# A change to a kernel

A Trainium2 kernel in raw Bass. Each change is traced through the code before it is run; then its result is given, and at the end why.

## The inputs

From the reference program:

~~~python
kernel_name = 'mk_gps_d1_gnn_r8_e2f42a'
~~~

The reference program's inputs, by name, type and shape:

~~~text
x: float32 [6250, 256]
src: int32 [200000]
dst: int32 [200000]
L0_gnn_W0: float32 [256, 256]
L0_gnn_b0: float32 [256]
L0_gnn_g0: float32 [256]
L0_gnn_beta0: float32 [256]
L0_gnn_W1: float32 [256, 256]
L0_gnn_b1: float32 [256]
L0_gnn_g1: float32 [256]
L0_gnn_beta1: float32 [256]
L0_mix_w_qkv: float32 [1536, 256]
L0_mix_w_out: float32 [256, 512]
L0_mix_b_out: float32 [256]
L0_ffn_Wr: float32 [256, 8]
L0_ffn_br: float32 [8]
L0_ffn_W1: float32 [8, 256, 512]
L0_ffn_b1: float32 [8, 512]
L0_ffn_W2: float32 [8, 512, 256]
L0_ffn_b2: float32 [8, 256]
L0_ffn_gamma: float32 [256]
L0_ffn_beta: float32 [256]
~~~

## The kernel

This version passes the check below. Parts that the changes do not touch are left out, as marked.

~~~python
from contextlib import ExitStack
import concourse.bass as bass
from concourse import mybir
F32 = mybir.dt.float32
F16 = mybir.dt.float16
I32 = mybir.dt.int32
I16 = mybir.dt.int16
U16 = mybir.dt.uint16
ALU = mybir.AluOpType
ACT = mybir.ActivationFunctionType
AX = mybir.AxisListType
P = 128
N = 6250
E = 200000
D = 256
DC = D // P
NT = 50
LAST = N // P
BLK = LAST + 1
NB = BLK + 1
EC = 1568
PAD_NODE = BLK * P
NCH = 1616
TW = 1632
GB = 8
SB = 16
SEGS = (64, 160, 576, 768)
SC = max(SEGS)
HB = NB // 2
NP = NT // 2
AW = D + 1
RW = 2 * D + 2
HEADS, DH = 8, 64
PAIRS = HEADS // 2
INNER = HEADS * DH
NE, F = 8, 512
FJ = 2 * F // P
EPS = 1e-5
X_SCALE = 2048.0
CAP = float(-(-N * 5 // (4 * NE)))
assert (E + (NB - 1) * (P - 1)) // P <= NCH and NCH % (2 * GB) == 0 and EC % (2 * SB) == 0
assert E <= P * EC and (E + (NB - 1) * (P - 1)) // P + -(-(P * EC - E) // P) <= TW
assert sum(SEGS) == EC and all(c % (2 * SB) == 0 for c in SEGS)
class Chain:
    def __init__(self, eng, sem):
        self.eng, self.sem, self.n, self.at = eng, sem, 0, 0
    def link(self, ins):
        ins.then_inc(self.sem, 1)
        self.n += 1
        self.eng.wait_ge(self.sem, self.at + self.n)
        if not isinstance(self.at, int):
            self.eng.nop(nofuse=True)
    def loop(self, count, links, body):
        first = self.n
        with self.eng.Fori(0, count) as i:
            self.at = i * links
            body(i)
            assert self.n - first == links, self.n - first
        self.at, self.n = 0, first + count * links
def pairs(eng, body):
    for p in range(2):
        body(p, p)
    with eng.Fori(1, (NP - 3) // 2) as i:
        for b in range(2):
            body(i * 2 + b, b)
    for p in range(NP - 3, NP):
        body(p, p % 2)
def gps_layer(nc, x, src, dst, w0, b0, g0, be0, w1, b1, g1, be1, wq, wkv, wo, bo,
              wr, br, fw1, fb1, fw2, fb2, ga, be, out):
    ctx = ExitStack()
    with ctx:
        def sb(name, shape, dt=F32):
            return ctx.enter_context(nc.sbuf_tensor(name, shape, dt))
        def sem(name):
            return ctx.enter_context(nc.semaphore(name))
        sorted_edges = nc.dram_tensor("sorted_edges", [P * TW, 1], I32, kind="Internal").ap()
        table = [nc.dram_tensor(f"table{n}", [NT * P, 2 * D], F16, kind="Internal").ap() for n in range(2)]
        xs = sb("xs", [P, NT * D])
        xn = sb("xn", [P, NT * D])
        agg = sb("agg", [P, NT * AW])
# ... lines 81 to 92 left out
        small = sb("small", [P, 320])
# ... lines 94 to 102 left out
        unscale_c = sb("unscale_c", [P, 2])
        fsc = sb("ffn_scales", [P, 8])
        aggi = agg[:, :].bitcast(I32)
        aggh = agg[:, :].bitcast(F16)
        e_src, e_dst = aggi[:, 0:EC], aggi[:, EC:2 * EC]
        e_pos, e_addr = agg[:, 2 * EC:3 * EC], aggi[:, 2 * EC:3 * EC]
        e_val = e_src
        e_blk = aggh[:, 6 * EC:7 * EC]
        e_mask = aggh[:, 7 * EC:8 * EC]
        e_scan = agg[:, 4 * EC:4 * EC + SC]
        m0 = 4 * EC + SC
        wkv_s = agg[:, m0:m0 + 2048]
        wq_s = agg[:, m0 + 2048:m0 + 3072]
        wo_s = agg[:, m0 + 3072:m0 + 4096]
        kv = agg[:, m0 + 4096:m0 + 5120]
        assert m0 + 5120 <= NT * AW
        ringf = ring[:, :, :, :].rearrange("p a b c -> p (a b c)").bitcast(F32)
        kv_sq = ringf[:, 0:1024]
        m_s = ringf[:, 1024:2048]
        dots_s = ringf[:, 2048:2560]
        zeros = ringf[:, 2560:3072]
        e_zero = ringf[:, 3072:3072 + SC // 2].bitcast(F16)
        e_sign = kv.bitcast(F16)[:, 0:EC]
        tri = ringf[:, 3456:3584]
        g_s = big[:, 0:512]
        gw = [big[:, 512:1024], big[:, 1024:1536]]
        gvec = [(big[:, 1536:1792], big[:, 1792:2048]), (big[:, 2048:2304], big[:, 2304:2560])]
        fw1_in, fw2_in = ringf[:, 0:2048], ringf[:, 2048:4096]
        w1p = big[:, 0:2048].bitcast(F16).rearrange("p (h c) -> p h c", h=2)
        w2p = big[:, 2048:4096].bitcast(F16).rearrange("p (h c) -> p h c", h=2)
        xfp = aggh.rearrange("p (t c) -> p t c", c=2 * AW)
        hid = [edst[:, n * 512:(n + 1) * 512].bitcast(F32) for n in range(2)]
        hp = ringf[:, 0:2048].bitcast(F16).rearrange("p (s h c) -> p s h c", s=4, h=2)
        fw_all = agg[:, 4 * EC + SC:4 * EC + SC + 4096]
        brow = [big[:, 2560:2816], big[:, 2816:3072]]
        b2two = xT[:, :, :].rearrange("p a b -> p (a b)")
        borow, b2row = big[0:1, 3072:3328], b2two[:, 0:D]
        stage = [big[:, 3328:3840], big[:, 0:512]]
        xTp = [xT[:, :, :].rearrange("p a b -> p (a b)"), ringf[:, 0:2 * D]]
        sel_f = sel[:, :, :, :].rearrange("p a b c -> p (a b c)").bitcast(F32)
        gab, beb = sel_f[:, 0:D], sel_f[:, D:2 * D]
        cnt = small[:, 0:NB]
        iota_b = small[:, 50:100]
        base = small[:, 100:150]
        nhalf = small[:, 150:200]
# ... lines 148 to 155 left out
        mean_s = ringf[:, 0:D]
        bank = [ctx.enter_context(nc.psum_tensor(f"bank{n}", [P, 512], F32)) for n in range(8)]
        def split(b):
            return sel[:, b, :, :].rearrange("p k c -> p (k c)").rearrange("p (t h d) -> p t h d", t=2, h=2)
        def two(ap):
            return ap.rearrange("p (t d) -> p t d", t=2)
        def both(ap):
            return ap.unsqueeze(1).to_broadcast([P, 2, D])
        def tile(buf, t, n=1):
            return buf[:, bass.ds(t * D, n * D)]
        s_edges, s_w, s_wmix, s_tabinit = sem("edges_in"), sem("weights_in"), sem("mix_weights_in"), sem("table_init")
        s_x = [sem(f"x_in{n}") for n in range(5)]
        s_const = sem("constants")
        s_pre = sem("pool_steps")
        s_cnt, s_tot, s_tot2, s_blkc, s_blkp = (sem("counts_ready"), sem("totals_ready"), sem("ends_column"),
                                                sem("chunk_compare"), sem("chunk_blocks"))
        s_endc, s_blkm = sem("block_ends"), sem("chunk_blocks_product")
        s_ci, s_sc = sem("chunk_iota"), sem("table_scales")
        s_rank = sem("segment_ranked")
        s_cin, s_sgn = sem("count_inputs"), sem("sign_sums")
        s_sidx = sem("scatter_indices")
        s_scat = [sem("scatter_even"), sem("scatter_odd")]
        s_back, s_tab = sem("sorted_back"), [[sem(f"table{l}_{p}_written") for p in ("even", "odd")] for l in range(2)]
        s_dve = sem("dve_chain")
        s_act = sem("act_chain")
        block = ctx.enter_context(nc.Block())
        s_sq1, s_rs1, s_nrm = sem("ln1_var"), sem("ln1_std"), sem("ln1_done")
        s_hi = [sem("table0_high"), sem("table1_high")]
        s_lo = [sem("table0_low"), sem("table1_low")]
        s_wc = sem("kv_weights_centred")
        s_mst, s_mtp, s_mxT, s_kvp, s_kvc, s_kvq, s_kvr, s_kvs, s_kn, s_dots = (
            sem("mix_staged"), sem("mix_transposed"), sem("mix_xT"), sem("kv_product"), sem("kv_copied"), sem("kv_squares"),
            sem("kv_var"), sem("kv_std"), sem("k_scaled"), sem("dots_added"))
        s_dd, s_mp, s_mc, s_gp, s_gc = (sem("dots_diag"), sem("m_product"), sem("m_copied"),
                                        sem("g_product"), sem("g_copied"))
        s_ost = sem("mixout_staged")
        s_otp, s_oxT, s_op, s_oa = sem("mixout_transposed"), sem("mixout_xT"), sem("mixout_product"), sem("mixout_added")
# ... lines 193 to 225 left out
        FN_GROUPS = LAST // 4
        assert LAST % 4 == 0
        @block.sync
        def _(sp):
            sp.dma_start(e_src, src).then_inc(s_edges, 16)
            sp.dma_start(e_dst, dst).then_inc(s_edges, 16)
            for n in range(5):
                w = NT // 5 * P
# ... lines 234 to 238 left out
            for l, (w, g, b, r) in enumerate(((w0, g0, be0, b0), (w1, g1, be1, b1))):
                sp.dma_start(gw[l].rearrange("p (c e) -> p c e", c=DC), w.rearrange("(c p) e -> p c e", p=P)).then_inc(s_w, 16)
                sp.dma_start(gvec[l][0], g.to_broadcast([P, D])).then_inc(s_w, 16)
                sp.dma_start(gvec[l][1], b.to_broadcast([P, D])).then_inc(s_w, 16)
                sp.dma_start(brow[l], r.to_broadcast([P, D])).then_inc(s_w, 16)
            sp.dma_start(borow, bo).then_inc(s_w, 16)
            sp.dma_start(wr_s[:, :].rearrange("p (c e) -> p c e", c=DC), wr.rearrange("(c p) e -> p c e", p=P)).then_inc(s_w, 16)
            sp.dma_start(br_s[:, :], br).then_inc(s_w, 16)
            def write_pair(l, p, b):
                sp.wait_ge(s_lo[l], p + 1)
                sp.dma_start(table[l][bass.ds(p * 2 * P, 2 * P), :].rearrange("(t p) c -> p t c", p=P),
                             sel[:, b, :, :].rearrange("p k c -> p (k c)").rearrange("p (t c) -> p t c", t=2)).then_inc(s_tab[l][b], 16)
            def write_table(l):
                with sp.Fori(0, NP // 2) as i:
                    for b in range(2):
                        write_pair(l, i * 2 + b, b)
                write_pair(l, NP - 1, 0)
            write_table(0)
            for n in range(4):
                if n == 0:
                    sp.wait_ge(s_oa, NP)
                else:
                    sp.wait_ge(s_wred, n)
# ... lines 262 to 271 left out
            for b in range(2):
                sp.wait_ge(s_scat[b], EC // 2 * 16)
            sp.dma_start(edst[:, :], sorted_edges.rearrange("(p c) o -> p (c o)", p=P)).then_inc(s_back, 16)
            write_table(1)
            sp.wait_ge(s_added[1], NCH + 4)
            sp.dma_start(gab, ga.to_broadcast([P, D])).then_inc(s_fvec, 16)
            sp.dma_start(beb, be.to_broadcast([P, D])).then_inc(s_fvec, 16)
            sp.wait_ge(s_pick, 1)
            _, chosen = nc.values_load_multi_w_load_instructions(small[0:1, 64:66].bitcast(I32), engines=(mybir.EngineType.SP,),
                                                                 min_val=0, max_val=NE - 1)
            for k, v in enumerate(chosen):
                sp.dma_start(fw1_in[:, k * 1024:(k + 1) * 1024].rearrange("p (c f) -> p c f", c=DC),
                             fw1[bass.ds(v, 1), :, :].rearrange("o (c p) f -> p (o c) f", p=P)).then_inc(s_fw1, 16)
                sp.dma_start(small[:, 80 + 4 * k:84 + 4 * k], fb1[bass.ds(v, 1), :, :].rearrange("o p c -> p (o c)")).then_inc(s_fw1, 16)
            for k, v in enumerate(chosen):
                sp.dma_start(fw2_in[:, k * 1024:(k + 1) * 1024].rearrange("p (c f) -> p c f", c=F // P),
                             fw2[bass.ds(v, 1), :, :].rearrange("o (c p) f -> p (o c) f", p=P)).then_inc(s_fw2, 16)
                sp.dma_start(b2two[:, k * D:(k + 1) * D], fb2[bass.ds(v, 1), :].to_broadcast([P, D])).then_inc(s_fw2, 16)
            with sp.Fori(0, FN_GROUPS) as g:
                sp.wait_ge(s_out, g + 1)
                sp.dma_start(out[bass.ds(g * 4 * P, 4 * P), :].rearrange("(t p) d -> p t d", p=P),
                             tile(xn, g * 4, 4).rearrange("p (t d) -> p t d", d=D)).then_inc(s_fdma, 16)
            sp.wait_ge(s_out, FN_GROUPS + 1)
            sp.dma_start(out[LAST * P:LAST * P + P, :], xn[:, LAST * D:LAST * D + D]).then_inc(s_fdma, 16)
            sp.wait_ge(s_fdma, 16 * (FN_GROUPS + 1))
        @block.gpsimd
        def _(pool):
            ch = Chain(pool, s_pre)
            pool.memset(small[:, :], 0.0).then_inc(s_const, 1)
            pool.wait_ge(s_const, 1)
            pool.iota(iota_b, [[1, NB]], base=0, channel_multiplier=0, allow_small_or_imprecise_dtypes=True).then_inc(s_const, 1)
            pool.memset(ones[:, :], 1.0).then_inc(s_const, 1)
            pool.iota(iota_p[:, :], [[1, P]], base=0, channel_multiplier=0, allow_small_or_imprecise_dtypes=True).then_inc(s_const, 1)
            ch.link(pool.memset(tri, 1.0))
            ch.link(pool.memset(ident[:, :], 0.0))
            ch.link(pool.memset(valid[:, :], 1.0))
            pool.affine_select(out=tri, in_=tri, compare_op=ALU.is_gt, fill=0.0, base=0,
                               pattern=[[1, P]], channel_multiplier=-1).then_inc(s_const, 1)
            pool.affine_select(out=ident[:, :], in_=ident[:, :], compare_op=ALU.not_equal, fill=1.0, base=0,
                               pattern=[[-1, P]], channel_multiplier=1).then_inc(s_const, 1)
            pool.affine_select(out=valid[:, :], in_=valid[:, :], compare_op=ALU.is_ge, fill=0.0, base=N - LAST * P - 1,
                               pattern=[[0, 1]], channel_multiplier=-1).then_inc(s_const, 1)
            pool.memset(eps_c[:, :], EPS).then_inc(s_const, 1)
            ch.link(pool.iota(edst[:, :], [[0, TW // 48], [1, 48]], base=0, channel_multiplier=48))
            ch.link(pool.tensor_scalar(edst[:, :], edst[:, :], 256.0, 128.0, op0=ALU.mult, op1=ALU.add))
            pool.dma_start(sorted_edges.rearrange("(p c) o -> p (c o)", p=P), edst[:, :]).then_inc(s_tabinit, 16)
            pool.iota(e_cmp, [[1, TW]], base=0, channel_multiplier=0, allow_small_or_imprecise_dtypes=True).then_inc(s_ci, 1)
            pool.wait_ge(s_tabinit, 16)
            def scatters(i, v):
                for b in range(2):
                    col = (i * 2 + b) * SB
                    if v:
                        pool.wait_ge(s_scat[b], i * (SB * 16))
                        pool.nop(nofuse=True)
                    pool.tensor_copy(idx_ring[:, b, :], e_addr[:, bass.ds(col, SB)]).then_inc(s_sidx, 1)
                    pool.tensor_copy(val_ring[:, b, :], e_val[:, bass.ds(col, SB)]).then_inc(s_sidx, 1)
                    pool.wait_ge(s_sidx, i * 4 + 2 * b + 2)
                    pool.nop(nofuse=True)
# ... lines 330 to 333 left out
            for n, cols in enumerate(SEGS):
                pool.wait_ge(s_rank, n + 1)
                if n == 0:
                    scatters(0, False)
# ... lines 338 to 342 left out
            for l in range(2):
                for b in range(2):
                    pool.wait_ge(s_tab[l][b], (NP + 1 - b) // 2 * 16)
                with pool.Fori(0, NCH // (2 * GB)) as i:
                    for b in range(2):
                        pool.wait_ge(s_gidx[l], i * 2 + b + 1)
                        pool.nop(nofuse=True)
                        for k in range(GB):
                            pool.indirect_dma_start(ring[:, b, k, 0:2 * D], None, table[l],
                                                    bass.IndirectOffsetOnAxis(ap=idx_ring[:, b, k:k + 1], axis=0)).then_inc(s_gath[l][b], 16)
                if l == 0:
                    pool.wait_ge(s_z[0], NP)
                    pool.memset(agg[:, :], 0.0).then_inc(s_zero, 1)
                with pool.Fori(0, NP) as p:
# ... lines 357 to 360 left out
            def xf_stage(p, b):
                pool.wait_ge(s_xf, p + 1)
                if not isinstance(p, int) or p >= 2:
                    pool.wait_ge(s_ft, p - 1)
                pool.nop(nofuse=True)
                pool.tensor_copy(stage[b], tile(xn, p * 2, 2)).then_inc(s_xc, 1)
            pairs(pool, xf_stage)
            pool.wait_ge(s_fvec, 32)
            with pool.Fori(0, NP) as p:
                pool.tensor_tensor(two(tile(xs, p * 2, 2)), two(tile(xs, p * 2, 2)), both(beb), op=ALU.add).then_inc(s_resb, 1)
            pool.wait_ge(s_xc, NP)
            pool.wait_ge(s_b2, 1)
            with pool.Fori(0, NP) as p:
                pool.tensor_tensor(two(tile(xn, p * 2, 2)), two(tile(xn, p * 2, 2)), both(b2row), op=ALU.add).then_inc(s_xfb, 1)
        @block.scalar
        def _(act):
            ch = Chain(act, s_act)
            act.wait_ge(s_const, 8)
            act.wait_ge(s_cin, 1)
            with act.Fori(0, (NB - HB) // 5) as i:
                for k in range(5):
                    b = i * 5 + k + HB
                    act.activation(e_sign, e_blk, ACT.Sign, bias=nhalf[:, bass.ds(b, 1)],
                                   accum_out=small[:, bass.ds(b + 200, 1)]).then_inc(s_act, 1)
                    act.wait_ge(s_act, i * 5 + k + 1)
                    act.nop(nofuse=True)
            act.sem_inc(s_sgn, 1)
            act.wait_ge(s_sq1, 1)
            act.activation(rstd[:, :], var_all, ACT.Sqrt, bias=eps_c[:, :]).then_inc(s_rs1, 1)
            def table_high(l, p, b):
                if not isinstance(p, int) or p >= 2:
                    act.wait_ge(s_tab[l][b], (p - b) * 8)
                    act.nop(nofuse=True)
                act.activation(split(b)[:, :, 0, :], two(tile(xn, p * 2, 2)), ACT.Copy,
                               scale=scale_c[:, l:l + 1]).then_inc(s_hi[l], 1)
            def first_high(p, b):
                act.wait_ge(s_nrm, p + 1)
                act.nop(nofuse=True)
                table_high(0, p, b)
            act.wait_ge(s_sc, 1)
            pairs(act, first_high)
            with act.Fori(0, NT) as t:
                act.activation(stage[0][:, 0:D], tile(xn, t), ACT.Copy).then_inc(s_mst, 1)
                act.wait_ge(s_mtp, t + 1)
                act.nop(nofuse=True)
# ... lines 406 to 408 left out
                act.activation(kv[:, 0:512], bank[0][:, :], ACT.Copy)
                act.activation(kv[:, 512:1024], bank[1][:, :], ACT.Copy).then_inc(s_kvc, 1)
                act.wait_ge(s_kvc, t + 1)
                act.nop(nofuse=True)
                act.activation(kv_sq, kv, ACT.Square).then_inc(s_kvq, 1)
                act.wait_ge(s_kvr, t + 1)
                act.nop(nofuse=True)
# ... lines 416 to 422 left out
            def mixout(p, b):
                act.activation(stage[0], tile(xn, p * 2, 2), ACT.Copy).then_inc(s_ost, 1)
                act.wait_ge(s_otp, p + 1)
                act.nop(nofuse=True)
                act.activation(xTp[b], bank[4 + b][:, :], ACT.Copy).then_inc(s_oxT, 1)
            pairs(act, mixout)
            for l in range(2):
                with act.Fori(0, NCH // (2 * GB)) as i:
                    for b in range(2):
                        act.wait_ge(s_chunk[l], (i * 2 + b + 1) * GB)
                        act.nop(nofuse=True)
                        act.activation(idx_ring[:, b, 0:GB], edst[:, bass.ds((i * 2 + b) * GB, GB)], ACT.Copy).then_inc(s_gidx[l], 1)
                def zT(p, b):
                    act.wait_ge(s_zt[l], p + 1)
                    if not isinstance(p, int) or p >= 2:
                        act.wait_ge(s_h[l], p - 1)
                    act.nop(nofuse=True)
                    act.activation(xTp[b], bank[4 + b][:, :], ACT.Copy).then_inc(s_zc[l], 1)
                pairs(act, zT)
                act.wait_ge(s_var[l], 1)
                act.activation(rstd[:, :], var_all, ACT.Sqrt, bias=eps_c[:, :]).then_inc(s_std[l], 1)
                def silu(p, b):
                    act.wait_ge(s_gb[l], p + 1)
                    act.nop(nofuse=True)
                    act.activation(tile(xn, p * 2, 2), tile(xn, p * 2, 2), ACT.Silu).then_inc(s_y[l], 1)
                    if l == 0:
                        act.wait_ge(s_y[0], p + 1)
                        act.nop(nofuse=True)
                        table_high(1, p, b)
                act.wait_ge(s_sc, 2)
                pairs(act, silu)
            act.wait_ge(s_var[2], 1)
            act.activation(rstd[:, :], var_all, ACT.Sqrt, bias=eps_c[:, :]).then_inc(s_std[2], 1)
            def xfT(p, b):
                act.wait_ge(s_ft, p + 1)
                act.nop(nofuse=True)
                act.activation(xfp[:, bass.ds(p * 2, 2), 0:D], two(bank[4 + b][:, :]), ACT.Copy, scale=X_SCALE).then_inc(s_fc, 1)
            pairs(act, xfT)
            for n in range(3):
# ... lines 462 to 471 left out
            def gelus(g, nt, before):
                w = nt * P
                for j in range(FJ):
# ... lines 475 to 479 left out
                    act.activation(hid[j % 2][:, 0:w], bank[4 + j % 4][:, 0:w], ACT.Gelu,
                                   bias=small[:, 80 + j:81 + j], scale=fsc[:, 3:4]).then_inc(s_gelu, 1)
                    act.wait_ge(s_gelu, n + 1)
                    if j == 3 and (not isinstance(g, int) or g > 0):
# ... lines 484 to 490 left out
            def std(g):
                act.wait_ge(s_fvar, g + 1)
                act.nop(nofuse=True)
                act.activation(small[:, 24:28], small[:, 20:24], ACT.Sqrt, bias=eps_c[:, :]).then_inc(s_fstd, 1)
            gelus(0, 4, False)
            with act.Fori(1, FN_GROUPS) as g:
# ... lines 497 to 500 left out
        def _(pe):
# ... lines 502 to 505 left out
            mm(bank[1][:, 0:NB], ones[:, :], cnt, start=True, stop=True)
            mm(bank[2][0:NB, 0:1], cnt, ones[:, 0:1], start=True, stop=True).then_inc(s_tot, 1)
            pe.wait_ge(s_tot2, 1)
            mm(bank[3][0:BLK, 0:1], tri[0:BLK, 0:BLK], small[0:BLK, 301:302], start=True, stop=False)
# ... lines 510 to 549 left out
            def transposes(stage_b, out_bank):
                for q in range(2 * DC):
                    m = pe.transpose(out_bank[:, q * P:(q + 1) * P], stage_b[:, q * P:(q + 1) * P], ident[:, :])
                return m
            def mixout(p, b):
                pe.wait_ge(s_ost, p + 1)
                transposes(stage[0], bank[4 + b]).then_inc(s_otp, 1)
                pe.wait_ge(s_oxT, p + 1)
                if not isinstance(p, int) or p >= 2:
                    pe.wait_ge(s_oa, p - 1)
                for q in range(2):
                    for c in range(DC):
                        mm(bank[b][:, q * D:(q + 1) * D], xTp[b][:, (q * DC + c) * P:(q * DC + c + 1) * P],
                           g_s[:, c * D:(c + 1) * D], start=c == 0, stop=False)
                    m = mm(bank[b][:, q * D:(q + 1) * D], ones[0:1, :], borow, start=False, stop=True)
                m.then_inc(s_op, 1)
            pairs(pe, mixout)
            pe.wait_ge(s_wred, 5)
            pe.wait_ge(s_oa, NP)
            for n in range(3):
                m = mm(bank[6][0:1, n * P:(n + 1) * P], small[:, 44 + n:45 + n], ident[:, :], start=True, stop=True)
# ... lines 571 to 573 left out
            for l in range(2):
# ... lines 575 to 577 left out
                if l == 0:
                    pe.wait_ge(s_oa, NP)
                with pe.Fori(0, NCH // (2 * GB)) as i:
                    for b in range(2):
# ... lines 582 to 589 left out
                def z_transposes(p, b):
                    pe.wait_ge(s_z[l], p + 1)
                    transposes(stage[b], bank[4 + b]).then_inc(s_zt[l], 1)
                def product(p, b):
                    if not isinstance(p, int) or p + 1 < NP:
                        z_transposes(p + 1, 1 - b)
                    pe.wait_ge(s_zc[l], p + 1)
                    if not isinstance(p, int) or p >= 2:
                        pe.wait_ge(s_hc[l], p - 1)
                    for q in range(2):
                        for c in range(DC):
                            m = mm(bank[6 + b][:, q * D:(q + 1) * D], xTp[b][:, (q * DC + c) * P:(q * DC + c + 1) * P],
                                   gw[l][:, c * D:(c + 1) * D], start=c == 0, stop=c == DC - 1)
                    m.then_inc(s_h[l], 1)
# ... lines 604 to 623 left out
            PARTS = ((0, 0), (0, 1), (1, 0))
            pe.wait_ge(s_w1l, 2)
            pe.wait_ge(s_fl, NP)
            def ups(g, j, nt):
                k, jj = j // 4, j % 4
                n = g * FJ + j
                if not isinstance(g, int) or n >= 4:
                    pe.wait_ge(s_gelu, n - 3)
                for c in range(DC):
                    w = k * 1024 + c * 512 + jj * P
                    for a, b in PARTS:
                        m = mm(bank[4 + j % 4][:, 0:nt * P], w1p[:, a, w:w + P],
                               xfp[:, bass.ds(g * 4, nt), b * D + c * P:b * D + (c + 1) * P],
                               start=c == a == b == 0, stop=c == DC - 1 and a == 1)
                m.then_inc(s_up, 1)
# ... lines 639 to 652 left out
            def experts(g, nt, after):
                for j in range(FJ):
                    if j + 2 < FJ:
                        ups(g, j + 2, nt)
                    elif after:
                        ups(g + 1, j + 2 - FJ, after)
                    downs(g, j, nt)
            ups(0, 0, 4)
            ups(0, 1, 4)
            experts(0, 4, 4)
            with pe.Fori(1, FN_GROUPS - 1) as g:
                experts(g, 4, 4)
            experts(FN_GROUPS - 1, 4, 1)
            experts(FN_GROUPS, 1, 0)
        @block.vector
        def _(dve):
            ch = Chain(dve, s_dve)
            link = ch.link
            dve.wait_ge(s_const, 8)
            dve.wait_ge(s_edges, 32)
            link(dve.tensor_scalar(e_addr, e_src, 7, None, op0=ALU.arith_shift_right))
            link(dve.tensor_copy(e_blk, e_addr))
            link(dve.tensor_scalar(e_src, e_src, P - 1, None, op0=ALU.bitwise_and))
            link(dve.scalar_tensor_tensor(e_val, e_dst, 256.0, e_src, op0=ALU.mult, op1=ALU.add))
            link(dve.memset(e_zero, 0.0))
            link(dve.tensor_scalar(nhalf, iota_b, -1.0, 0.5, op0=ALU.mult, op1=ALU.add))
            dve.sem_inc(s_cin, 1)
            def count(i):
                for k in range(5):
                    b = i * 5 + k
                    link(dve.tensor_scalar(e_mask, e_blk, iota_b[:, bass.ds(b, 1)], 0.0, op0=ALU.is_equal, op1=ALU.add,
                                           accum_out=cnt[:, bass.ds(b, 1)]))
            ch.loop(HB // 5, 5, count)
            link(dve.memset(small[:, NB + 200:NB + 201], -float(EC)))
            dve.wait_ge(s_sgn, 1)
            link(dve.tensor_tensor(cnt[:, HB:NB], small[:, HB + 200:NB + 200], small[:, HB + 201:NB + 201], op=ALU.subtract))
            dve.tensor_scalar(cnt[:, HB:NB], cnt[:, HB:NB], 0.5, None, op0=ALU.mult).then_inc(s_cnt, 1)
            dve.wait_ge(s_tot, 1)
            link(dve.tensor_scalar(tmpi, bank[1][:, 0:NB], float(P - 1), None, op0=ALU.add))
            link(dve.tensor_scalar(tmpi, tmpi, 7, None, op0=ALU.arith_shift_right))
            link(dve.tensor_copy(tmp, tmpi))
            link(dve.tensor_tensor_scan(cend, tmp, e_zero[:, 0:NB], 0.0, op0=ALU.add, op1=ALU.add))
            link(dve.tensor_sub(tmp, cend, tmp))
            link(dve.scalar_tensor_tensor(base, tmp, float(P), bank[0][:, 0:NB], op0=ALU.mult, op1=ALU.add))
            link(dve.tensor_scalar(base, base, -1.0, None, op0=ALU.add))
            link(dve.tensor_scalar(tmpi[0:NB, 0:1], bank[2][0:NB, 0:1], float(P - 1), None, op0=ALU.add))
            link(dve.tensor_scalar(tmpi[0:NB, 0:1], tmpi[0:NB, 0:1], 7, None, op0=ALU.arith_shift_right))
            dve.tensor_copy(small[0:NB, 301:302], tmpi[0:NB, 0:1]).then_inc(s_tot2, 1)
            for n, width in enumerate(SEGS):
                cols = slice(sum(SEGS[:n]), sum(SEGS[:n + 1]))
                scan = e_scan[:, 0:width]
                mask = e_mask[:, 0:width]
                def rank(i):
                    for k in range(5):
                        b = i * 5 + k
                        link(dve.tensor_scalar(mask, e_blk[:, cols], iota_b[:, bass.ds(b, 1)], None, op0=ALU.is_equal))
                        link(dve.tensor_tensor_scan(scan, mask, e_zero[:, 0:width], base[:, bass.ds(b, 1)], op0=ALU.add, op1=ALU.add))
                        dve.tensor_copy(base[:, bass.ds(b, 1)], scan[:, width - 1:width])
                        link(dve.copy_predicated(e_pos[:, cols], mask.bitcast(U16), scan))
                ch.loop(NB // 5, 15, rank)
                ip = e_addr[:, cols]
                link(dve.tensor_copy(ip, e_pos[:, cols]))
                link(dve.tensor_scalar(scan.bitcast(I32), ip, 7, None, op0=ALU.arith_shift_right))
                link(dve.tensor_scalar(ip, ip, P - 1, None, op0=ALU.bitwise_and))
                dve.scalar_tensor_tensor(ip, ip, float(TW), scan.bitcast(I32), op0=ALU.mult, op1=ALU.add).then_inc(s_rank, 1)
                dve.wait_ge(s_rank, n + 1)
            dve.wait_ge(s_endc, 1)
            link(dve.tensor_copy(small[0:BLK, 302:303], bank[3][0:BLK, 0:1]))
            dve.wait_ge(s_ci, 1)
            dve.tensor_scalar(e_cmp, e_cmp, small[0:BLK, 302:303], None, op0=ALU.is_ge).then_inc(s_blkc, 1)
            dve.wait_ge(s_blkm, 1)
            for n in range(4):
                w = TW // 4
                ins = dve.tensor_copy(blk_row[0:1, n * w:(n + 1) * w], bank[n][0:1, 0:w])
            ins.then_inc(s_blkp, 1)
            def stat_tile(buf, t):
                return dve.bn_stats(stats[:, bass.ds(t * 6, 6)], tile(buf, t))
            def variances(ready):
                sv = stats[:, :].rearrange("p (t c) -> p t c", c=6)
                link(dve.tensor_tensor(mean_all, sv[:, :, 1], sv[:, :, 4], op=ALU.add))
                link(dve.tensor_scalar(mean_all, mean_all, 0.5, None, op0=ALU.mult))
                link(dve.tensor_tensor(nmr[:, :], sv[:, :, 1], sv[:, :, 4], op=ALU.subtract))
                link(dve.tensor_tensor(nmr[:, :], nmr[:, :], nmr[:, :], op=ALU.mult))
                link(dve.tensor_tensor(var_all, sv[:, :, 2], sv[:, :, 5], op=ALU.add))
                link(dve.tensor_scalar(nmr[:, :], nmr[:, :], 0.25, None, op0=ALU.mult))
                dve.scalar_tensor_tensor(var_all, var_all, 1.0 / D, nmr[:, :], op0=ALU.mult, op1=ALU.add).then_inc(ready, 1)
            def finish_stats(std, value, signal=True):
                dve.wait_ge(std, value)
                link(dve.reciprocal(rstd[:, :], rstd[:, :]))
                ins = dve.scalar_tensor_tensor(nmr[:, :], mean_all, -1.0, rstd[:, :], op0=ALU.mult, op1=ALU.mult)
                if signal:
                    ins.then_inc(s_nmr, 1)
                else:
                    link(ins)
# ... lines 747 to 754 left out
            def table_low(l, p, b):
                dve.wait_ge(s_hi[l], p + 1)
                dve.nop(nofuse=True)
                dve.scalar_tensor_tensor(split(b)[:, :, 1, :], two(tile(xn, p * 2, 2)), scale_c[:, l:l + 1],
                                         split(b)[:, :, 0, :], op0=ALU.mult, op1=ALU.subtract).then_inc(s_lo[l], 1)
            def norm_pair(p):
                for q in range(2):
                    t = p * 2 + q
                    ins = dve.tensor_scalar(tile(xn, t), tile(xs, t), rstd[:, bass.ds(t, 1)], nmr[:, bass.ds(t, 1)],
                                            op0=ALU.mult, op1=ALU.add)
                return ins
            def first(p, b):
                if isinstance(p, int) and p == 0:
                    norm_pair(0).then_inc(s_nrm, 1)
                if not isinstance(p, int) or p + 1 < NP:
                    norm_pair(p + 1).then_inc(s_nrm, 1)
                table_low(0, p, b)
# ... lines 772 to 775 left out
            link(dve.tensor_scalar(small[:, 0:32], small[:, 0:32], -1.0 / DH, None, op0=ALU.mult))
            dve.tensor_tensor(wg, wg, small[:, 0:32].unsqueeze(2).to_broadcast([P, 32, DH]), op=ALU.add).then_inc(s_wc, 1)
            dve.memset(zeros, 0.0).then_inc(s_wc, 1)
            link(dve.memset(dots_s, 0.0))
            def kv_tile(t):
                dve.wait_ge(s_kvq, t + 1)
                dve.nop(nofuse=True)
                link(dve.tensor_reduce(small[:, 0:16], kv_sq.rearrange("p (g e) -> p g e", e=DH), axis=AX.X, op=ALU.add))
                link(dve.tensor_scalar(small[:, 0:16], small[:, 0:16], 1.0 / DH, EPS, op0=ALU.mult, op1=ALU.add))
                dve.tensor_tensor(small[:, 16:24], small[:, 0:8], small[:, 8:16], op=ALU.mult).then_inc(s_kvr, 1)
                dve.wait_ge(s_kvs, t + 1)
                dve.nop(nofuse=True)
                link(dve.reciprocal(small[:, 32:40], small[:, 24:32]))
                kg = kv[:, 0:512].rearrange("p (g e) -> p g e", e=DH)
                dve.tensor_tensor(kg, kg, small[:, 32:40].unsqueeze(2).to_broadcast([P, 8, DH]), op=ALU.mult).then_inc(s_kn, 1)
            ch.loop(NT, 3, kv_tile)
            dve.wait_ge(s_dots, NT + 1)
            for h in range(2):
# ... lines 794 to 796 left out
                if h == 0:
                    link(ins)
            ins.then_inc(s_dd, 1)
            with dve.Fori(0, NP // 2) as i:
                for b in range(2):
# ... lines 802 to 804 left out
                    dve.tensor_tensor(tile(xs, p * 2, 2), tile(xs, p * 2, 2), bank[b][:, :], op=ALU.add).then_inc(s_oa, 1)
            dve.wait_ge(s_op, NP)
            dve.tensor_tensor(tile(xs, NT - 2, 2), tile(xs, NT - 2, 2), bank[0][:, :], op=ALU.add).then_inc(s_oa, 1)
            dve.wait_ge(s_w, 16 * 11)
# ... lines 809 to 824 left out
            for n in range(4):
                dve.wait_ge(s_wmax, 16 * (n + 1))
                dve.tensor_reduce(small[:, 304 + n:305 + n], fw_all, axis=AX.X, op=ALU.max, apply_absolute_value=True).then_inc(s_wred, 1)
            dve.wait_ge(s_wmax, 16 * 5)
            link(dve.tensor_reduce(small[:, 46:47], fw_all[:, 0:NE * F // P], axis=AX.X, op=ALU.max, apply_absolute_value=True))
# ... lines 830 to 851 left out
            for l in range(2):
                def selectors(i, b):
                    dve.wait_ge(s_chunk[l], (i * 2 + b + 1) * GB)
                    dve.nop(nofuse=True)
                    dve.tensor_tensor(sel[:, b, :, :], iota_p[:, :].unsqueeze(1).to_broadcast([P, GB, P]),
                                      esrc[:, bass.ds((i * 2 + b) * GB, GB)].unsqueeze(2).to_broadcast([P, GB, P]),
                                      op=ALU.is_equal).then_inc(s_sel[l][b], 1)
                for b in range(2):
                    dve.wait_ge(s_tab[l][b], (NP + 1 - b) // 2 * 16)
                for b in range(2):
                    selectors(0, b)
# ... lines 863 to 876 left out
                            part = agg[:, bass.ds(where[k] * AW, AW)]
                            dve.tensor_tensor(part, part, bank[k % 4][:, 0:AW], op=ALU.add).then_inc(s_added[l], 1)
                        selectors(i + 1, b)
                dve.wait_ge(s_added[l], NCH + 4)
                u = small[:, 0:NT]
                link(dve.tensor_scalar(u, aggv[:, :, D], 1.0, None, op0=ALU.max))
                link(dve.reciprocal(u, u))
                link(dve.tensor_scalar(u, u, unscale_c[:, l:l + 1], None, op0=ALU.mult))
                def z_pair(p, b):
                    if not isinstance(p, int) or p >= 2:
                        dve.wait_ge(s_zt[l], p - 1)
                        dve.nop(nofuse=True)
                    for q in range(2):
                        t = p * 2 + q
                        ins = dve.scalar_tensor_tensor(stage[b][:, q * D:(q + 1) * D], agg[:, bass.ds(t * AW, D)],
                                                       small[:, bass.ds(t, 1)], tile(xn, t), op0=ALU.mult, op1=ALU.add)
                    ins.then_inc(s_z[l], 1)
                def h_pair(p, b):
                    dve.wait_ge(s_h[l], p + 1)
                    dve.nop(nofuse=True)
                    dve.tensor_tensor(two(tile(xn, p * 2, 2)), two(bank[6 + b][:, :]), both(brow[l]), op=ALU.add).then_inc(s_hc[l], 1)
                    if not isinstance(p, int) or p + 2 < NP:
                        z_pair(p + 2, b)
                    dve.wait_ge(s_hc[l], p + 1)
                    dve.nop(nofuse=True)
                    for q in range(2):
                        stat_tile(xn, p * 2 + q).then_inc(s_st[l], 1)
                z_pair(0, 0)
                z_pair(1, 1)
                pairs(dve, h_pair)
                dve.wait_ge(s_st[l], NT)
                variances(s_var[l])
                finish_stats(s_std[l], 1, False)
                if l == 0:
                    link(dve.memset(ring[:, :, :, 2 * D:2 * D + 1], 1.0))
                def scaled(p):
                    for q in range(2):
                        t = p * 2 + q
                        ins = dve.scalar_tensor_tensor(tile(xn, t), tile(xn, t), rstd[:, bass.ds(t, 1)], gvec[l][0],
                                                       op0=ALU.mult, op1=ALU.mult)
                    ins.then_inc(s_nr[l], 1)
                def emit(p, b):
                    if not isinstance(p, int) or p + 2 < NP:
# ... lines 920 to 922 left out
                    else:
                        dve.wait_ge(s_y[1], p + 1)
                        dve.nop(nofuse=True)
                        dve.tensor_tensor(tile(xs, p * 2, 2), tile(xs, p * 2, 2), tile(xn, p * 2, 2), op=ALU.add).then_inc(s_res, 1)
                        dve.wait_ge(s_res, p + 1)
                        dve.nop(nofuse=True)
# ... lines 929 to 936 left out
            def xfT_low(p, b):
                if not isinstance(p, int) or p + 2 < NP:
                    norm_pair(p + 2).then_inc(s_xf, 1)
                dve.wait_ge(s_fc, p + 1)
                dve.nop(nofuse=True)
                dve.scalar_tensor_tensor(xfp[:, bass.ds(p * 2, 2), D:2 * D], two(bank[4 + b][:, :]), X_SCALE,
                                         xfp[:, bass.ds(p * 2, 2), 0:D], op0=ALU.mult, op1=ALU.subtract).then_inc(s_fl, 1)
            norm_pair(0).then_inc(s_xf, 1)
            norm_pair(1).then_inc(s_xf, 1)
            pairs(dve, xfT_low)
            dve.wait_ge(s_mean, 1)
            for c in range(DC):
                ins = dve.tensor_scalar(mean_s[:, c * P:(c + 1) * P], ones[:, :], bank[c][:, 0:1], 1.0 / N, op0=ALU.mult, op1=ALU.mult)
            ins.then_inc(s_mb, 1)
            w8, e8, c8, o8, p8 = (small[:, 8 * n:8 * n + 8] for n in (0, 1, 2, 3, 4))
            one = small[:, 60:61]
            def softmax(src_ap, dst_ap, n):
                link(dve.tensor_reduce(one, src_ap, axis=AX.X, op=ALU.max))
                dve.tensor_scalar(w8, src_ap, one, None, op0=ALU.subtract).then_inc(s_exin, 1)
                dve.wait_ge(s_ex, n)
                dve.nop(nofuse=True)
                link(dve.tensor_reduce(one, e8, axis=AX.X, op=ALU.add))
                link(dve.reciprocal(one, one))
                link(dve.tensor_scalar(dst_ap, e8, one, None, op0=ALU.mult))
# ... lines 961 to 991 left out
            for k in range(2):
                cols = slice(k * 1024, (k + 1) * 1024)
                dve.tensor_scalar(fw2_in[:, cols], fw2_in[:, cols], tw[k], fsc[:, 1:2], op0=ALU.mult, op1=ALU.mult).then_inc(s_w2t, 1)
            for k in range(2):
                cols = slice(k * 1024, (k + 1) * 1024)
                dve.wait_ge(s_w2h, k + 1)
                dve.tensor_tensor(w2p[:, 1, cols], fw2_in[:, cols], w2p[:, 0, cols], op=ALU.subtract).then_inc(s_w2l, 1)
            link(dve.tensor_scalar(b2two[:, D:2 * D], b2two[:, D:2 * D], tw[1], None, op0=ALU.mult))
            dve.scalar_tensor_tensor(b2row, b2row, tw[0], b2two[:, D:2 * D], op0=ALU.mult, op1=ALU.add).then_inc(s_b2, 1)
            def add_outputs(g, nt):
                dve.wait_ge(s_xfb, g * 2 + min(nt, 2))
                for q in range(nt):
                    t = g * 4 + q
                    dve.wait_ge(s_outp, t + 1)
                    dve.nop(nofuse=True)
                    dve.scalar_tensor_tensor(tile(xn, t), bank[q][:, 0:D], fsc[:, 4:5], tile(xn, t),
                                             op0=ALU.mult, op1=ALU.add).then_inc(s_fo, 1)
            def out_stats(g, nt):
                dve.wait_ge(s_fo, g * 4 + nt)
                dve.nop(nofuse=True)
                for q in range(nt):
                    ins = dve.bn_stats(stats[:, q * 6:q * 6 + 6], tile(xn, g * 4 + q))
                link(ins)
                for q in range(nt):
                    ins = dve.bn_aggr(mv[:, q * 2:q * 2 + 2], stats[:, q * 6:q * 6 + 6])
                link(ins)
                dve.tensor_copy(small[:, 20:20 + nt], mv[:, 0:2 * nt].rearrange("p (q c) -> p q c", c=2)[:, :, 1]).then_inc(s_fvar, 1)
            def out_norm(g, nt):
# ... lines 1020 to 1027 left out
                for q in range(nt):
                    t = g * 4 + q
                    ins = dve.scalar_tensor_tensor(tile(xn, t), tile(xn, t), small[:, 28 + q:29 + q], tile(xs, t),
                                                   op0=ALU.mult, op1=ALU.add)
                ins.then_inc(s_out, 1)
            def lows(g, nt, before):
                w = nt * P
                for j in range(FJ):
# ... lines 1036 to 1043 left out
                    if before and j == 5:
                        out_norm(g - 1, 4)
            dve.wait_ge(s_resb, NP)
            lows(0, 4, False)
            ch.loop(FN_GROUPS - 1, 3, lambda i: lows(i + 1, 4, True))
# ... lines 1049 to 1052 left out
def kernel(**inputs):
# ... lines 1054 to 1065 left out
    def row(name):
        return a[name].reshape(1, -1)
# ... lines 1068 to 1078 left out
    args = {n: nc.dram_tensor(f"in_{n}", v.shape, mybir.dt.from_np(v.dtype), kind="ExternalInput").ap() for n, v in arrays.items()}
    out = nc.dram_tensor("out", (NT * P, D), F32, kind="ExternalOutput").ap()
# ... lines 1081 to 1084 left out
~~~

## The check

Each version is built for the chip and then run in the instruction-level simulator with its race detector on. The run must end, and the outputs must be finite and agree with the reference within bounds. A version can fail by a data race, a semaphore race, a deadlock, NaN or inf, wrong values, a read of memory that it has not written, or a refusal by the build. The simulator fills memory that was never written with NaN and refuses most reads of bytes that still belong to an earlier tile.

## Change 1, to the kernel above

~~~diff
--- before.py
+++ after.py
@@ -24,9 +24,10 @@
 TW = 1632
 GB = 8
 SB = 16
-SEGS = (64, 160, 576, 768)
+ES, EW = 3, 64
+SEGS = (EW,) * ES + (608, 768)
 SC = max(SEGS)
-HB = NB // 2
+HB = 35
 NP = NT // 2
 AW = D + 1
 RW = 2 * D + 2
@@ -118,6 +119,11 @@
         assert m0 + 5120 <= NT * AW
         ringf = ring[:, :, :, :].rearrange("p a b c -> p (a b c)").bitcast(F32)
         kv_sq = ringf[:, 0:1024]
+        r_mask = xn[:, 0:NB * (EW + 1)].rearrange("p (b w) -> p b w", b=NB)
+        r_scan = xn[:, NB * (EW + 1):2 * NB * (EW + 1)].rearrange("p (b w) -> p b w", b=NB)
+        r_pos = xn[:, 2 * NB * (EW + 1):2 * NB * (EW + 1) + NB * EW].rearrange("p (b w) -> p b w", b=NB)
+        r0 = 2 * NB * (EW + 1) + NB * EW
+        r_keep = xn[:, r0:r0 + NB * (EW + 1) // 2].bitcast(F16)
         m_s = ringf[:, 1024:2048]
         dots_s = ringf[:, 2048:2560]
         zeros = ringf[:, 2560:3072]
@@ -171,7 +177,7 @@
                                                 sem("chunk_compare"), sem("chunk_blocks"))
         s_endc, s_blkm = sem("block_ends"), sem("chunk_blocks_product")
         s_ci, s_sc = sem("chunk_iota"), sem("table_scales")
-        s_rank = sem("segment_ranked")
+        s_rank, s_keep = sem("segment_ranked"), sem("block_starts")
         s_cin, s_sgn = sem("count_inputs"), sem("sign_sums")
         s_sidx = sem("scatter_indices")
         s_scat = [sem("scatter_even"), sem("scatter_odd")]
@@ -305,6 +311,8 @@
             ch.link(pool.memset(tri, 1.0))
             ch.link(pool.memset(ident[:, :], 0.0))
             ch.link(pool.memset(valid[:, :], 1.0))
+            ch.link(pool.memset(r_keep, 1.0))
+            pool.memset(r_keep.rearrange("p (b w) -> p b w", b=NB)[:, :, 0], 0.0).then_inc(s_keep, 1)
             pool.affine_select(out=tri, in_=tri, compare_op=ALU.is_gt, fill=0.0, base=0,
                                pattern=[[1, P]], channel_multiplier=-1).then_inc(s_const, 1)
             pool.affine_select(out=ident[:, :], in_=ident[:, :], compare_op=ALU.not_equal, fill=1.0, base=0,
@@ -381,10 +389,7 @@
                 for k in range(5):
                     b = i * 5 + k + HB
                     act.activation(e_sign, e_blk, ACT.Sign, bias=nhalf[:, bass.ds(b, 1)],
-                                   accum_out=small[:, bass.ds(b + 200, 1)]).then_inc(s_act, 1)
-                    act.wait_ge(s_act, i * 5 + k + 1)
-                    act.nop(nofuse=True)
-            act.sem_inc(s_sgn, 1)
+                                   accum_out=small[:, bass.ds(b + 200, 1)]).then_inc(s_sgn, 1)
             act.wait_ge(s_sq1, 1)
             act.activation(rstd[:, :], var_all, ACT.Sqrt, bias=eps_c[:, :]).then_inc(s_rs1, 1)
             def table_high(l, p, b):
@@ -672,21 +677,22 @@
             dve.wait_ge(s_edges, 32)
             link(dve.tensor_scalar(e_addr, e_src, 7, None, op0=ALU.arith_shift_right))
             link(dve.tensor_copy(e_blk, e_addr))
-            link(dve.tensor_scalar(e_src, e_src, P - 1, None, op0=ALU.bitwise_and))
-            link(dve.scalar_tensor_tensor(e_val, e_dst, 256.0, e_src, op0=ALU.mult, op1=ALU.add))
-            link(dve.memset(e_zero, 0.0))
             link(dve.tensor_scalar(nhalf, iota_b, -1.0, 0.5, op0=ALU.mult, op1=ALU.add))
             dve.sem_inc(s_cin, 1)
             def count(i):
                 for k in range(5):
                     b = i * 5 + k
-                    link(dve.tensor_scalar(e_mask, e_blk, iota_b[:, bass.ds(b, 1)], 0.0, op0=ALU.is_equal, op1=ALU.add,
-                                           accum_out=cnt[:, bass.ds(b, 1)]))
-            ch.loop(HB // 5, 5, count)
+                    ins = dve.tensor_scalar(e_mask, e_blk, iota_b[:, bass.ds(b, 1)], 0.0, op0=ALU.is_equal, op1=ALU.add,
+                                            accum_out=cnt[:, bass.ds(b, 1)])
+                link(ins)
+            ch.loop(HB // 5, 1, count)
             link(dve.memset(small[:, NB + 200:NB + 201], -float(EC)))
-            dve.wait_ge(s_sgn, 1)
+            dve.wait_ge(s_sgn, NB - HB)
             link(dve.tensor_tensor(cnt[:, HB:NB], small[:, HB + 200:NB + 200], small[:, HB + 201:NB + 201], op=ALU.subtract))
             dve.tensor_scalar(cnt[:, HB:NB], cnt[:, HB:NB], 0.5, None, op0=ALU.mult).then_inc(s_cnt, 1)
+            link(dve.tensor_scalar(e_src, e_src, P - 1, None, op0=ALU.bitwise_and))
+            link(dve.scalar_tensor_tensor(e_val, e_dst, 256.0, e_src, op0=ALU.mult, op1=ALU.add))
+            link(dve.memset(e_zero, 0.0))
             dve.wait_ge(s_tot, 1)
             link(dve.tensor_scalar(tmpi, bank[1][:, 0:NB], float(P - 1), None, op0=ALU.add))
             link(dve.tensor_scalar(tmpi, tmpi, 7, None, op0=ALU.arith_shift_right))
@@ -694,11 +700,30 @@
             link(dve.tensor_tensor_scan(cend, tmp, e_zero[:, 0:NB], 0.0, op0=ALU.add, op1=ALU.add))
             link(dve.tensor_sub(tmp, cend, tmp))
             link(dve.scalar_tensor_tensor(base, tmp, float(P), bank[0][:, 0:NB], op0=ALU.mult, op1=ALU.add))
-            link(dve.tensor_scalar(base, base, -1.0, None, op0=ALU.add))
+            link(dve.tensor_scalar(r_mask[:, :, 0], base, -1.0, None, op0=ALU.add))
             link(dve.tensor_scalar(tmpi[0:NB, 0:1], bank[2][0:NB, 0:1], float(P - 1), None, op0=ALU.add))
             link(dve.tensor_scalar(tmpi[0:NB, 0:1], tmpi[0:NB, 0:1], 7, None, op0=ALU.arith_shift_right))
             dve.tensor_copy(small[0:NB, 301:302], tmpi[0:NB, 0:1]).then_inc(s_tot2, 1)
-            for n, width in enumerate(SEGS):
+            def addresses(ip, scan):
+                link(dve.tensor_scalar(scan.bitcast(I32), ip, 7, None, op0=ALU.arith_shift_right))
+                link(dve.tensor_scalar(ip, ip, P - 1, None, op0=ALU.bitwise_and))
+                return dve.scalar_tensor_tensor(ip, ip, float(TW), scan.bitcast(I32), op0=ALU.mult, op1=ALU.add)
+            dve.wait_ge(s_keep, 1)
+            def rank_all(n):
+                link(dve.tensor_tensor(r_mask[:, :, 1:], e_blk[:, bass.ds(n * EW, EW)].unsqueeze(1).to_broadcast([P, NB, EW]),
+                                       iota_b.unsqueeze(2).to_broadcast([P, NB, EW]), op=ALU.is_equal))
+                link(dve.tensor_tensor_scan(r_scan.rearrange("p b w -> p (b w)"), r_keep, r_mask.rearrange("p b w -> p (b w)"),
+                                            0.0, op0=ALU.mult, op1=ALU.add))
+                dve.tensor_copy(r_mask[:, :, 0], r_scan[:, :, EW])
+                link(dve.tensor_tensor(r_pos, r_scan[:, :, 1:], r_mask[:, :, 1:], op=ALU.mult))
+                ip = e_addr[:, bass.ds(n * EW, EW)]
+                pos = e_pos[:, bass.ds(n * EW, EW)]
+                link(dve.tensor_reduce(pos, r_pos.rearrange("p b w -> p w b"), axis=AX.X, op=ALU.add))
+                link(dve.tensor_copy(ip, pos))
+                addresses(ip, e_scan[:, 0:EW]).then_inc(s_rank, 1)
+            ch.loop(ES, 7, rank_all)
+            link(dve.tensor_copy(base, r_mask[:, :, 0]))
+            for n, width in list(enumerate(SEGS))[ES:]:
                 cols = slice(sum(SEGS[:n]), sum(SEGS[:n + 1]))
                 scan = e_scan[:, 0:width]
                 mask = e_mask[:, 0:width]
@@ -710,11 +735,8 @@
                         dve.tensor_copy(base[:, bass.ds(b, 1)], scan[:, width - 1:width])
                         link(dve.copy_predicated(e_pos[:, cols], mask.bitcast(U16), scan))
                 ch.loop(NB // 5, 15, rank)
-                ip = e_addr[:, cols]
-                link(dve.tensor_copy(ip, e_pos[:, cols]))
-                link(dve.tensor_scalar(scan.bitcast(I32), ip, 7, None, op0=ALU.arith_shift_right))
-                link(dve.tensor_scalar(ip, ip, P - 1, None, op0=ALU.bitwise_and))
-                dve.scalar_tensor_tensor(ip, ip, float(TW), scan.bitcast(I32), op0=ALU.mult, op1=ALU.add).then_inc(s_rank, 1)
+                link(dve.tensor_copy(e_addr[:, cols], e_pos[:, cols]))
+                addresses(e_addr[:, cols], scan).then_inc(s_rank, 1)
                 dve.wait_ge(s_rank, n + 1)
             dve.wait_ge(s_endc, 1)
             link(dve.tensor_copy(small[0:BLK, 302:303], bank[3][0:BLK, 0:1]))
@@ -892,11 +914,11 @@
                                                        small[:, bass.ds(t, 1)], tile(xn, t), op0=ALU.mult, op1=ALU.add)
                     ins.then_inc(s_z[l], 1)
                 def h_pair(p, b):
+                    if not isinstance(p, int) or p + 2 < NP:
+                        z_pair(p + 2, b)
                     dve.wait_ge(s_h[l], p + 1)
                     dve.nop(nofuse=True)
                     dve.tensor_tensor(two(tile(xn, p * 2, 2)), two(bank[6 + b][:, :]), both(brow[l]), op=ALU.add).then_inc(s_hc[l], 1)
-                    if not isinstance(p, int) or p + 2 < NP:
-                        z_pair(p + 2, b)
                     dve.wait_ge(s_hc[l], p + 1)
                     dve.nop(nofuse=True)
                     for q in range(2):
~~~

### Trace

1. The diff in order.
 - Constants: `SEGS = (64, 64, 64, 608, 768)`, `HB = 35`.
 - New views `r_mask`, `r_scan`, `r_pos`, `r_keep` over `xn`.
 - New semaphore `s_keep`; Pool fills `r_keep`.
 - ScalarE sign loop: increments move from `s_act` to `s_sgn`, waits removed.
 - VectorE: `e_src`, `e_val`, `e_zero` writes move after `s_cnt`; count links once per five.
 - `base - 1` now goes to `r_mask[:, :, 0]`; `rank_all` handles three segments of 64; `addresses` is factored out.
 - `h_pair`: `z_pair(p + 2, b)` moves ahead of the `s_h` wait.

2. Constants. N = 6250 gives LAST = 48, BLK = 49, NB = 50. The segments sum to 192 + 608 + 768 = 1568 = EC; each is a multiple of 32. SC stays 768, so `e_scan`, `m0` and `e_zero` keep their places. `HB // 5` = 7 and `(NB - HB) // 5` = 3 are exact.

3. Views. `r_mask` takes words 0..3249 of `xn`, `r_scan` 3250..6499, `r_pos` 6500..9699, and `r_keep` 9700..11324, which is 3250 halves. `xn` has 12800 words. Does anyone else use `xn` that early? In print, `xn` is first written by `norm_pair` on VectorE, after the rank code, and ScalarE reads it only after `s_nrm`. The x-load lines 234 to 238 are left out; `norm_pair` takes its input from `xs`.

4. `r_keep`. Pool fills it with 1.0 through `ch.link`, whose wait precedes the strided memset of 0.0 to column 0 of each 65. That memset carries `then_inc(s_keep, 1)`; VectorE has `dve.wait_ge(s_keep, 1)` before `rank_all`. The link makes the WAW ordered even across Q7 cores. `s_const` still gets 8 increments: small, iota_b, ones, iota_p, tri, ident, valid, eps.

5. ScalarE loop. i = 0 covers b = 35..39, i = 1 covers 40..44, i = 2 covers 45..49; sums land in small columns 235..249. Each activation adds 1 to `s_sgn`, 15 in all, and `dve.wait_ge(s_sgn, NB - HB)` asks for 15. Column 250 is the VectorE memset of -1568. Count b is half of S(b) - S(b+1), where S(b) = 2·(edges at or above b) - 1568; for b = 49 the second term is -1568, correct.
 Can 15 be met before a sum lands? The increment is attached to each activation, and all 15 are needed.

6. Those activations all overwrite `e_sign` without a wait between them. Is that an unordered WAW? The Trainium skill's PSUM page states that ScalarE and VectorE queues are strict FIFO. Nothing reads `e_sign`, and the accumulator targets are distinct. Hence there is no stale read, and the final bytes do not matter. How strictly the detector treats same-engine WAW is a residual doubt, since printed passing code gives no exact twin.

7. `s_act` now gets nothing from this loop. `ch = Chain(act, s_act)` starts with n = 0, so any later link now counts from a semaphore at 0, which agrees. Parts of ScalarE code are left out; no printed wait names `s_act` with a fixed offset.

8. VectorE count. Seven trips, b = 0..34, one link each, matching `ch.loop(HB // 5, 1, count)`. The five instructions write separate `cnt` columns and the same `e_mask`, which nobody reads here. Inputs `e_blk` and `iota_b` are stable. The VectorE page says a following op does not start until the pipe empties, while warning that this does not protect a same-engine RAW; there is no RAW among the five. The fifth's wait covers the earlier ones by FIFO, and `s_cnt` comes later still.

9. Moved instructions. Before `s_cin`, only `e_addr`, `e_blk` and `nhalf` are needed, all linked. `e_src` masking and `e_val` come before any `s_rank`, so Pool's copy of `e_val` sees final values. `e_zero` is linked before the `cend` scan reads it. `e_addr` held src >> 7, already copied to `e_blk` by a linked op.

10. `rank_all`, n = 0. Column 0 of `r_mask` holds base - 1 by a linked op. The compare writes columns 1..64 in shape [128, 50, 64]. The scan computes keep·state + mask: at (b, 0) it gives 0 + start, and at (b, w) adds one per match. This equals the old per-block scan seeded with base. `r_scan` is fully written from words that all have writers, so no NaN enters, not even through the zero multiply.

11. The unlinked `dve.tensor_copy(r_mask[:, :, 0], r_scan[:, :, EW])` follows the linked scan. Does the next product read what it writes? It reads `r_mask[:, :, 1:]` and `r_scan[:, :, 1:]`; column 0 is disjoint. The copy's result is read first by the next scan, after several waited later ops on the FIFO. Middle trip n = 1 uses columns 64..127 and the carried starts; last trip n = 2 uses 128..191. Then `link(dve.tensor_copy(base, r_mask[:, :, 0]))` hands over the starts for the 608 segment.

12. Sum over b: each edge matches one block, padding assumed at block 49 as the old copy_predicated also required for coverage. The sum is one position plus 49 zeros, below 2^24 and exact. Shape [128, 64, 50] reduces to [128, 64]. The operands are all SBUF, partition start 0, with dim 0 as partitions. `e_blk` is fp16 beside fp32 `iota_b`, converted in an fp32 datapath.

13. Links per trip: compare, scan, product, reduce, copy, two in `addresses` = 7, matching the assert. The final instruction increments `s_rank` unwaited. The next trip rewrites `e_scan` only after five waited ops, and after trip 2 the linked base copy follows it; FIFO completion covers it. `s_rank` reaches 3, then 4 and 5 with waits n + 1 = 4 and 5. Pool waits 1..5 and reads disjoint columns. Part of the scatter loop is left out, but it takes `cols` from `SEGS`, and the first segment is still 64.

14. `h_pair`. z_pair(p+2) waits `s_zt` >= p + 1, that is, transpose p has freed `stage[b]`. Can this lock? At p = 0 it needs z_transposes(0), which needs only z 0. At p = 10 it needs transpose 10, issued at the head of product(9), after product(8), whose `s_hc` wait is 7; VectorE has already given 10. At p = 22 it writes z 24; for p = 23 and 24 it is skipped. It reads `xn` pair p+2, whereas h_pair(p) writes pair p only, so the values are the old ones. Bank 4+b is guarded by the `s_zc` wait in product. Pool's `agg` memset waits `s_z[0]` = 25, after the last agg read.

15. Weighing. No certain fault was found. The riskiest new access is the scan over `r_mask`/`r_keep` in borrowed `xn`, closed by `dve.wait_ge(s_keep, 1)` and the linked writes. The runner-up doubt is the unwaited rewrites of `e_sign` and `e_mask`, which rest on FIFO order. The forecast is that the version passes; if it fails, a race report on those rewrites is the likeliest form.

Verdict before the run: it passes the check (chance of passing: 82 in 100).

### Result

The version failed with a data race.

~~~text
RaceCondition: Single-core race (core 0)
WRITE(agg) without proper synchronization with prior op WRITE(agg) which is DVE instruction #4, but this WRITE is only synchronized with DVE instructions through #3.
Prior Instruction I-3543 : DVE TensorScalarPtr out=[dt.float16@agg_set+10976:[[25700, 128], [1, 1568]], dt.float32@small_set:R[DVE_tmp_3541][[320, 128], [1, 1]]] in=[dt.float16@agg_set+9408:[[25700, 128], [1, 1568]], dt.float32@small_set:R[DVE_tmp_3548][[320, 128], [1, 1]], 0] op0=AluOpType.is_equal reverse0=False op1=AluOpType.add reverse1=False apply_transpose=False is_tensor_scalar_addr=False is_scalar_tensor_tensor=False is_tensor_tensor_scan=False negate_second_output=False 
Current Instruction I-3556 : DVE TensorScalarPtr out=[dt.float16@agg_set+10976:[[25700, 128], [1, 1568]], dt.float32@small_set:R[DVE_tmp_3554][[320, 128], [1, 1]]] in=[dt.float16@agg_set+9408:[[25700, 128], [1, 1568]], dt.float32@small_set:R[DVE_tmp_3561][[320, 128], [1, 1]], 0] op0=AluOpType.is_equal reverse0=False op1=AluOpType.add reverse1=False apply_transpose=False is_tensor_scalar_addr=False is_scalar_tensor_tensor=False is_tensor_tensor_scan=False negate_second_output=False 
  Fi
~~~

## Trying a fix

The message reports two count instructions, prior I-3543 and current I-3556, each writing fp16 mask output at `agg_set+10976` (7·1568, `e_mask`). The current write is synchronized only through DVE #3, the linked `nhalf`, while the prior one is #4; the text is cut after `Fi`. Change 1 set `link(ins)` outside the loop over `k`, so five writes of `e_mask` share one wait. Queue order is not completion, contrary to steps 6 and 8. The printed ScalarE loop has the same slip on `e_sign`. A repair must order the rewrites or separate their targets. Ten separate outputs in `xn`, with one wait per trip on either engine, keep the thinned waits, where a link per instruction would undo them. They take words 0 to 7839, below `r_keep` at 9700.

~~~diff
--- before.py
+++ after.py
@@ -125,4 +125,5 @@
         r0 = 2 * NB * (EW + 1) + NB * EW
         r_keep = xn[:, r0:r0 + NB * (EW + 1) // 2].bitcast(F16)
+        c_out = xn[:, 0:10 * EC // 2].bitcast(F16).rearrange("p (k c) -> p k c", k=10)
         m_s = ringf[:, 1024:2048]
         dots_s = ringf[:, 2048:2560]
@@ -389,6 +390,8 @@
                 for k in range(5):
                     b = i * 5 + k + HB
-                    act.activation(e_sign, e_blk, ACT.Sign, bias=nhalf[:, bass.ds(b, 1)],
+                    act.activation(c_out[:, 5 + k, :], e_blk, ACT.Sign, bias=nhalf[:, bass.ds(b, 1)],
                                    accum_out=small[:, bass.ds(b + 200, 1)]).then_inc(s_sgn, 1)
+                act.wait_ge(s_sgn, i * 5 + 5)
+                act.nop(nofuse=True)
             act.wait_ge(s_sq1, 1)
             act.activation(rstd[:, :], var_all, ACT.Sqrt, bias=eps_c[:, :]).then_inc(s_rs1, 1)
@@ -683,5 +686,5 @@
                 for k in range(5):
                     b = i * 5 + k
-                    ins = dve.tensor_scalar(e_mask, e_blk, iota_b[:, bass.ds(b, 1)], 0.0, op0=ALU.is_equal, op1=ALU.add,
+                    ins = dve.tensor_scalar(c_out[:, k, :], e_blk, iota_b[:, bass.ds(b, 1)], 0.0, op0=ALU.is_equal, op1=ALU.add,
                                             accum_out=cnt[:, bass.ds(b, 1)])
                 link(ins)
~~~

Within a trip the five outputs are disjoint, and the wait at its end precedes their reuse. VectorE waits for `s_sgn` 15 before its rank code overwrites the ScalarE outputs, and its own outputs are covered by its link. The 7840 borrowed words fit. The remaining risk is a left-out early user of `xn`, or a hidden report on the unlinked column copy in `rank_all`, whose elements are disjoint from the product's reads. A pass is likely. Chance of passing: 80 in 100.

The patched version passed the check.

The run confirms that the patched version passes, though it was not run on a chip. The patch cures the fault: writes within a trip no longer overlap, and reuse follows a wait. It gives back part of the thinned ordering on ScalarE, where change 1 had no wait; the wait after the last trip guards no reuse. No run tested the ScalarE hunk alone. The feared report on the unlinked column copy did not come.

## Why change 1 failed

This checker asks that two writes of the same bytes by VectorE have a completion wait or an explicit drain between them, whether or not anything reads the bytes. It is not a rule for every engine: the matmuls of one accumulation group in `product` write the same PSUM bytes with no wait between them, and that code passes. Before the change, `link(...)` around each count supplied that wait. The mask values are never read, the sums go to separate columns, and the link on the fifth precedes later use. The Trainium skill's PSUM page calls the VectorE queue strict FIFO. Since these mask values are dead, their order alone could not change an output value; what the patch removes is the reported overlap. No chip run is shown.

The trace in hindsight. Step 8 went wrong in its conclusion. Its words "there is no RAW among the five" are true but do not settle the case. It noticed that the five write "the same `e_mask`" but took queue order as enough for write-after-write. The removed lines of the diff showed the danger, since they put `link(` around every count. Step 4 had credited exactly such a link with ordering a write-after-write, yet step 8 did not ask for one.

Step 6 raised the question for `e_sign` and closed it on FIFO order and on the data being dead, although the removed `act.wait_ge(s_act, i * 5 + k + 1)` had separated those writes. That overlap is absent from the patched version, and no run reported it by itself. Step 15 named both rewrites as the likeliest failure but ranked them below a pass. The 15 sign increments of step 5, the 7 links of step 13 and the `h_pair` waits of step 14 hold.

To carry over. When a change thins out completion waits on VectorE or ScalarE, list every output of the instructions left between two waits, discarded mask outputs included, and look for shared bytes. The run shows that the checker reports such a rewrite on VectorE even where nothing reads the bytes.
